# A change to a kernel

A Trainium2 kernel in raw Bass. Each change is traced through the code before it is run; then its result is given, and at the end why.

## The inputs

From the reference program:

~~~python
kernel_name = 'mk_perceiver_d1_seqx_r4_e643f4'
~~~

The reference program's inputs, by name, type and shape:

~~~text
x: float32 [32, 64, 256]
ctx_1024: float32 [32, 1601, 256]
_lenS2: int32 [32]
L0_xattn_Wk: float32 [256, 256]
L0_xattn_bk: float32 [256]
L0_xattn_Wq: float32 [256, 256]
L0_xattn_bq: float32 [256]
L0_xattn_Wv: float32 [256, 256]
L0_xattn_bv: float32 [256]
L0_attn_W_w: float32 [768, 256]
L0_attn_W_b: float32 [768]
L0_attn_proj_w: float32 [256, 256]
L0_attn_proj_b: float32 [256]
L0_attn_ln_g: float32 [256]
L0_attn_ln_b: float32 [256]
L0_attn_rpb: float32 [1023, 16]
L0_ffn_w_gate: float32 [768, 256]
L0_ffn_w_up: float32 [768, 256]
L0_ffn_w_down: float32 [256, 768]
~~~

## The kernel

This version passes the check below. Parts that the changes do not touch are left out, as marked.

~~~python
from contextlib import ExitStack
import numpy as np
import concourse.bass as bass
from concourse import mybir
ALU = mybir.AluOpType
ACT = mybir.ActivationFunctionType
AX = mybir.AxisListType
F32 = mybir.dt.float32
F16 = mybir.dt.float16
I32 = mybir.dt.int32
I16 = mybir.dt.int16
U16T = mybir.dt.uint16
P = 128
B, SQ, D, H = 32, 64, 256, 16
DH = D // H
LK = 1601
KT = D // P
ROWS = B * SQ
TILES = ROWS // P
PAIRS = H // 2
NT = -(-LK // P)
LAST = LK - (NT - 1) * P
CH = 512
HALF = 2 * CH
NCH = -(-LK // CH)
W_SCALE = 256.0
MASK = 32768.0
ROW_M, ROW_MASK, KROWS = 96, 104, 105
Q_SCALE = 0.25 / W_SCALE
LN_EPS = 1e-5
ROUND = 12582912.0
# ... lines 32 to 39 stand in the diff
    c[:, C_ID:C_ID + P] = np.eye(P)
    for a in range(2):
        c[:, C_HM + a] = (p % 32) // DH == a
        c[:, C_HQ + a] = np.where(p < ROW_M, c[:, C_HM + a], 1.0)
# ... lines 44 to 50 stand in the diff
    ("ST", 1), ("V", 1),
    ("PV", 0), ("PV", 1), ("ST", 2), ("MX", 0), ("MX", 1), ("V", 2), ("MX", 2),
    ("ST", 3), ("MX", 3), ("V", 3), ("MX", 4), ("MX", 5),
    ("PV", 2), ("PV", 3), ("ST", 4), ("MX", 6), ("MX", 7), ("V", 4), ("MX", 8),
    ("ST", 5), ("MX", 9), ("V", 5), ("MX", 10), ("MX", 11),
    ("PV", 4), ("PV", 5), ("ST", 6), ("MX", 12), ("MX", 13), ("V", 6), ("MX", 14),
# ... lines 57 to 71 left out
BANKED = ("K", "V", "MX", "MT", "OT")
# ... lines 73 to 100 left out
def cross_attention(nc, sb, ctx, dram):
    def alloc(name, shape, dt):
        return ctx.enter_context(nc.sbuf_tensor(name, shape, dt))
    def psum(name, shape):
        return ctx.enter_context(nc.psum_tensor(name, shape, F32))
    def sem(name):
        return ctx.enter_context(nc.semaphore(name))
    X, CST, STAT = sb["X"], sb["CST"], sb["STAT"]
# ... lines 109 to 111 left out
    VE, SD, VT = alloc("VE", [P, TILES], F32), alloc("SD", [P, TILES], F32), alloc("VT", [P, TILES], F32)
# ... lines 113 to 117 left out
    BK = alloc("BK", [P, KT], F32)
    BV = alloc("BV", [P, D], F32)
# ... lines 120 to 131 left out
    V = [alloc(f"V{u}", [P, NT, H, VW], F32) for u in range(2)]
# ... lines 133 to 136 left out
    MCOL = alloc("MCOL", [P, P], F32)
# ... lines 138 to 140 left out
    S_PS = [psum(f"S_PS{i}", [P, H * SQ]) for i in range(2)]
    O_PS = psum("O_PS", [P, 512])
# ... lines 143 to 147 left out
    XN = V1[:, 2500:2500 + 4 * D].rearrange("p (a d) -> p a d", a=4)
# ... lines 149 to 158 left out
    EARLY = CH // P
    LATE = 2 * EARLY + 6
# ... lines 161 to 164 left out
    mask_ready, mask_out, zeroed, constant = (sem(s) for s in ("mask_ready", "mask_out", "zeroed", "constant"))
# ... lines 166 to 174 left out
    v_ps, v_sb = sem("v_ps"), sem("v_sb")
    qs_ready = sem("qs_ready")
    mx_ps, mx_done, m_col, m_ps, m_rows = (sem(s) for s in ("mx_ps", "mx_done", "m_col", "m_ps", "m_rows"))
    s_ps, p_sb, pv_done, o_sb, o_ps, o_step = (sem(s) for s in ("s_ps", "p_sb", "pv_done", "o_sb", "o_ps", "o_step"))
    def need(eng, s, value):
        if value > 0:
            eng.wait_ge(s, value)
# ... lines 182 to 439 left out
        for dst, src in small:
# ... lines 441 to 516 left out
    def _(dve):
# ... lines 518 to 602 left out
        def normal_low(r):
            for v in (2 * r, 2 * r + 1):
                cols = slice(2 * v * P, (2 * v + 2) * P)
# ... lines 606 to 644 left out
        early, first = statistics(list(range(EARLY)), in_x0, 0)
# ... lines 646 to 662 left out
        dve.tensor_tensor(XT_LO[:, :, 0:CH], Q32[0], XT_HI[:, :, 0:CH], ALU.subtract).then_inc(q_lo0, 1)
        dve.wait_ge(in_tok, 16)
        dve.tensor_scalar(KMH, TOKI, LENP[:, 0:1], -MASK, ALU.is_ge, ALU.mult).then_inc(mask_ready, 1)
        split_w(W_RAW[2], WV_HI[:, :, :], WV_LO[:, :, :], in_wv, 6)
        late, first = statistics(list(range(EARLY, TILES)), in_x1, LATE)
# ... lines 668 to 674 left out
def deviations(dve, stat, mv, ve, sd, r, t, step, root_ready, base=0):
    for i in range(TILES):
        dve.bn_aggr(mv[:, i, :], stat[:, i, :]).then_inc(step, 1)
    dve.wait_ge(step, base + TILES)
    dve.tensor_scalar(ve, mv[:, :, 1], LN_EPS, None, ALU.add).then_inc(step, 1)
# ... lines 680 to 682 left out
INNER = 768
FT = INNER // P
WBLOCK = 32
WCOLS = INNER * D // P
WBLOCKS = WCOLS // WBLOCK
A_MAX = 32767.0
W_MAX = 7.0
TINY = 1e-12
U16 = 65536.0
CHUNKS = FT * ROWS // CH
RINGW = 5
def sem(nc, ctx, name):
    return ctx.enter_context(nc.semaphore(name))
def turned(xr, c):
# ... lines 697 to 714 stand in the diff
AGGREGATED = [10, 20, 24, 28, 30, 32]
ROOT_GUESS = 1597463007.0
MAXIMA = [(0, 4), (4, 8), (8, 10), (10, 14), (14, 16)]
def self_attention(nc, sb, ctx, dram):
    def alloc(name, shape, dt):
        return ctx.enter_context(nc.sbuf_tensor(name, shape, dt))
    def psum(name, shape):
        return ctx.enter_context(nc.psum_tensor(name, shape, F32))
    X, CST, STAT, XR, WGT, AM = sb["X"], sb["CST"], sb["STAT"], sb["XR"], sb["WGT"], sb["AM"]
    XN = alloc("XN2", [P, TILES, D], F32)
    MV = alloc("MV2", [P, TILES, 2], F32)
    VE, SD, RS, VT, VU = (alloc(s, [P, TILES], F32) for s in ("VE2", "SD2", "RS2", "VT2", "VU2"))
    WRAW = alloc("WRAW2", [P, KT, 3 * D], F32)
# ... lines 728 to 762 stand in the diff
    place = {x: at for at, x in enumerate(units)}
    def ring_of(at):
        return at % WIDE if at < len(SETUP) else at % NARROW
    def bank_of(x):
        return RINGS[ring_of(place[x])]
    def free_bank(eng, x):
        past = [y for y in units[:place[x]] if ring_of(place[y]) == ring_of(place[x])]
# ... lines 770 to 779 stand in the diff
        if value > 0:
            eng.wait_ge(s, value)
    def live(t):
        return 0 <= t < TILES
# ... lines 784 to 812 stand in the diff
    def _(pe):
        def setup(x):
            kind, r, i = x
            free_bank(pe, x)
            bank = bank_of(x)
            if kind == "TN":
                for s in range(2):
                    t = 4 * r + 2 * i + s
                    pe.wait_ge(sm["xn"], t + 1)
                    for k in range(KT):
# ... lines 823 to 844 stand in the diff
                pe.wait_ge(sm["wg_val"], 1)
                for s, o in enumerate(os):
                    last = pe.transpose(bank[:, s * P:(s + 1) * P], WN[:, (o * KT + k) * P:(o * KT + k + 1) * P], CST[:, C_ID:C_ID + P])
                last.then_inc(sm["wg_ps"], 1)
            else:
                for s in range(2):
                    t = 4 * r + 2 * i + s
                    pe.wait_ge(sm["xn3"], t + 1)
# ... lines 853 to 897 stand in the diff
                t = s - 1
                if t == 0:
                    for x in SETUP:
                        if ring_of(place[x]) >= NARROW:
                            emptied(pe, x)
# ... lines 903 to 909 stand in the diff
            setup(x)
    @block.scalar
    def _(act):
        def setup(x):
            kind, r, i = x
            bank, n = bank_of(x), number[x] + 1
            if kind == "TN":
                act.wait_ge(sm["tr_ps"], n)
                nc.scalar.activation(XR[:, r, 0, :, 2 * i * P:(2 * i + 2) * P], bank.rearrange("p (k c) -> p k c", k=KT), ACT.Copy)\
                    .then_inc(sm["xhi"], 1)
# ... lines 920 to 936 stand in the diff
                act.wait_ge(sm["wg_ps"], n)
                nc.scalar.activation(WGT[0][:, k, os[0] * P:(os[-1] + 1) * P], bank[:, 0:len(os) * P], ACT.Copy, scale=W_SCALE)\
# ... lines 939 to 975 stand in the diff
            if s == 16:
                act.wait_ge(sm["chain"], CHAIN * 2)
                normal_again(range(0, 4))
# ... lines 979 to 985 stand in the diff
        setup(ENDING[1])
        act.wait_ge(sm["chain"], CHAIN * 6)
        normal_again(range(14, 16))
        setup(ENDING[2])
    @block.gpsimd
    def _(pool):
# ... lines 992 to 1019 stand in the diff
                pool.tensor_tensor(T[:, s % 3], T[:, s % 3], MX[:, s % 2].unsqueeze(3).broadcast_to([P, PAIRS, 2, SQ]),
                                   ALU.subtract).then_inc(sm["t_sub"], 1)
            if live(s - 1):
                t = s - 1
# ... lines 1024 to 1029 stand in the diff
                pool.tensor_tensor(X[:, t:t + 4, :], X[:, t:t + 4, :], LB[:, :].unsqueeze(1).broadcast_to([P, 4, D]), ALU.add)\
                    .then_inc(sm["xb"], 1)
            for x in BESIDE.get(s, []):
                setup(x)
    @block.vector
    def _(dve):
        def setup(x):
            kind, r, i = x
            bank, n = bank_of(x), number[x] + 1
            if kind == "TN":
                cols = slice(2 * i * P, (2 * i + 2) * P)
                dve.wait_ge(sm["xhi"], n)
# ... lines 1042 to 1051 stand in the diff
                dve.wait_ge(sm["wg_hi"], n)
                dve.scalar_tensor_tensor(WGT[1][:, k, cols], bank[:, 0:len(os) * P], W_SCALE, WGT[0][:, k, cols],
                                         ALU.mult, ALU.subtract).then_inc(sm["wg_lo"], 1)
        def normal(tiles):
            for t in tiles:
# ... lines 1057 to 1087 stand in the diff
            v, t, r = VE[:, span], VU[:, span], RS[:, span]
            for i in range(lo, hi):
                dve.bn_aggr(MV[:, i, :], STAT[:, i, :]).then_inc(sm["aggr"], 1)
            dve.wait_ge(sm["aggr"], AGGREGATED[base])
            dve.tensor_scalar(v, MV[:, span, 1], LN_EPS, None, ALU.add).then_inc(sm["chain"], 1)
            dve.wait_ge(sm["chain"], n + 1)
            dve.tensor_scalar(r.bitcast(I32), v.bitcast(I32), -0.5, ROOT_GUESS, ALU.mult, ALU.add).then_inc(sm["chain"], 1)
            for e in range(3):
                dve.wait_ge(sm["chain"], n + 2 + 3 * e)
                dve.tensor_tensor(t, r, r, ALU.mult).then_inc(sm["chain"], 1)
                dve.wait_ge(sm["chain"], n + 3 + 3 * e)
                dve.scalar_tensor_tensor(t, t, -0.5, v, ALU.mult, ALU.mult).then_inc(sm["chain"], 1)
                dve.wait_ge(sm["chain"], n + 4 + 3 * e)
                dve.scalar_tensor_tensor(r, t, 1.5, r, ALU.add, ALU.mult).then_inc(sm["chain"], 1)
            dve.wait_ge(sm["chain"], n + 11)
            dve.scalar_tensor_tensor(VT[:, span], MV[:, span, 0], -1.0, r, ALU.mult, ALU.mult).then_inc(sm["chain"], 1)
            dve.wait_ge(sm["chain"], n + 12)
        def add_rows(tiles):
            for t in tiles:
                n = 2 * t
                dve.scalar_tensor_tensor(XN[:, t, :], XN[:, t, :], MV[:, t, 0:1], LG[:, :], ALU.subtract, ALU.mult).then_inc(sm["x2"], 1)
                dve.wait_ge(sm["x2"], n + 1)
                dve.wait_ge(sm["xb"], t // 4 + 1)
                dve.scalar_tensor_tensor(X[:, t, :], XN[:, t, :], RS[:, t:t + 1], X[:, t, :], ALU.mult, ALU.add).then_inc(sm["x2"], 1)
                dve.wait_ge(sm["x2"], n + 2)
                dve.bn_stats(STAT[:, t, :], X[:, t, :]).then_inc(sm["y_stat"], 1)
        def maximum(i):
            lo, hi = MAXIMA[i]
            dve.wait_ge(sm["xn3"], hi)
            dve.tensor_reduce(AM[:, 0, i:i + 1], XN[:, lo:hi, :].rearrange("p t d -> p (t d)"), AX.X, ALU.max,
                              apply_absolute_value=True).then_inc(sm["xm"], 1)
        for s in range(STEPS):
# ... lines 1120 to 1142 stand in the diff
                need(dve, sm["t_norm"], t - 1)
# ... lines 1144 to 1149 stand in the diff
                scale_rows(*NORMS[1], 2)
                add_rows(range(*NORMS[1]))
                dve.wait_ge(sm["y_stat"], 14 + 14)
                scale_rows(*NORMS[1], 3)
                maximum(0)
        maximum(1)
        dve.wait_ge(sm["y_stat"], 16 + 14)
        scale_rows(*NORMS[2], 4)
        add_rows(range(*NORMS[2]))
        dve.wait_ge(sm["y_stat"], 16 + 16)
# ... lines 1160 to 1180 left out
def feed_forward(nc, sb, ctx, dram):
    def alloc(name, shape, dt):
        return ctx.enter_context(nc.sbuf_tensor(name, shape, dt))
    def psum(name, shape):
        return ctx.enter_context(nc.psum_tensor(name, shape, F32))
    X, CST, XR, WGT, AM = sb["X"], sb["CST"], sb["XR"], sb["WGT"], sb["AM"]
    WS = alloc("WS", [P, 2, WBLOCKS], F32)
    WI = alloc("WI", [P, 2, WBLOCKS], F32)
    WUT = [alloc(f"WUT_{h}", [P, KT, INNER], F16) for h in ("HI", "LO")]
    WDT = [alloc(f"WDT_{h}", [P, FT, D], F16) for h in ("HI", "LO")]
    UR = alloc("UR", [P, ROWS // 2 + FT * ROWS], F32)
# ... lines 1192 to 1195 left out
    WN_DOWN = alloc("WN_DOWN", [P, WCOLS], F32)
# ... lines 1197 to 1206 left out
    WN = [UR[:, 0:WCOLS], WN_DOWN[:, :]]
    PARTS = UR[:, 0:FT * ROWS].bitcast(F16).rearrange("p (a f r) -> p a f r", a=2, f=FT)
# ... lines 1209 to 1211 left out
        lo = ROWS // 2 + (f - 1) * ROWS if f else 0
# ... lines 1213 to 1215 left out
    sm = {s: sem(nc, ctx, s) for s in names}
# ... lines 1217 to 1221 left out
    def groups(w):
        dst, outs, ins = weights[w]
# ... lines 1224 to 1232 left out
        for lo, hi in OUT_STORES:
# ... lines 1234 to 1237 left out
    def _(pool):
        for w in range(2):
            def wide(t):
                return t[:, w, :].unsqueeze(2).broadcast_to([P, WBLOCKS, WBLOCK])
            blk = WN[w].rearrange("p (b e) -> p b e", e=WBLOCK)
# ... lines 1243 to 1343 left out
        for lo, hi in OUT_COLS:
            nc.scalar.activation(GI[:, :, lo:hi], G[:, :, lo:hi], ACT.Copy, scale=INV[:, 4:5]).then_inc(sm["oi"], 1)
    @block.vector
    def _(dve):
# ... lines 1348 to 1411 left out
        for kind, i in UP_DVE:
# ... lines 1413 to 1431 left out
            else:
                dve.wait_ge(sm["gv"], i + 1)
                dve.tensor_reduce(AM[:, 3, i:i + 1], G[:, i, :], AX.X, ALU.max, apply_absolute_value=True).then_inc(sm["g2m"], 1)
# ... lines 1435 to 1437 left out
        for f in range(FT):
# ... lines 1439 to 1442 left out
            dve.tensor_reduce(AM[:, 4, f:f + 1], G[:, f, :], AX.X, ALU.max, apply_absolute_value=True).then_inc(sm["om"], 1)
        column(4, sm["om"], FT)
        scales(4)
        dve.tensor_scalar(SCD, SC[:, 4:5], 1 / W_SCALE, None, ALU.mult).then_inc(sm["const"], 1)
        for c, (lo, hi) in enumerate(OUT_COLS):
            dve.wait_ge(sm["oi"], c + 1)
            dve.tensor_copy(PARTS[:, 0, :, lo:hi], GI[:, :, lo:hi]).then_inc(sm["oh"], 1)
            dve.wait_ge(sm["oh"], c + 1)
            dve.tensor_tensor(PARTS[:, 1, :, lo:hi], GI[:, :, lo:hi], PARTS[:, 0, :, lo:hi], ALU.subtract).then_inc(sm["ol"], 1)
# ... lines 1452 to 1456 left out
def program(nc, out, **dram):
    with ExitStack() as top:
        kmask = nc.dram_tensor("kmask", (B, LK), F16).ap()
        sb = {"X": top.enter_context(nc.sbuf_tensor("X", [P, TILES, D], F32)),
              "CST": top.enter_context(nc.sbuf_tensor("CST", [P, C_ALL], F32)),
              "STAT": top.enter_context(nc.sbuf_tensor("STAT", [P, TILES, 6], F32))}
        dram = dict(dram, kmask=kmask, out=out)
        with ExitStack() as ctx:
            cross_attention(nc, sb, ctx, dram)
        sb["XR"] = top.enter_context(nc.sbuf_tensor("XR", [P, ROWS // CH, 2, KT, CH], F16))
        sb["WGT"] = [top.enter_context(nc.sbuf_tensor(f"WGT_{h}", [P, KT, INNER], F16)) for h in ("HI", "LO")]
        sb["AM"] = top.enter_context(nc.sbuf_tensor("AM", [P, 5, 24], F32))
        with ExitStack() as ctx:
# ... lines 1470 to 1483 stand in the diff
        x=c(np.asarray(inp["x"]).reshape(ROWS, D)),
        ctx_t=c(np.asarray(inp["ctx_1024"]).transpose(0, 2, 1)),
        lens=c(np.asarray(inp["_lenS2"]).reshape(1, B)),
# ... lines 1487 to 1496 stand in the diff
def kernel(**inputs):
    import concourse.bacc as _bacc
    from concourse.bass_utils import run_bass_kernel_spmd as _run
    nc = _bacc.Bacc("TRN2", target_bir_lowering=False, num_devices=1)
    arrays, aps = {}, {}
    for name, a in arrays_of(inputs).items():
        arrays[f"in_{name}"] = a
        aps[name] = nc.dram_tensor(f"in_{name}", a.shape, mybir.dt.from_np(a.dtype), kind="ExternalInput").ap()
    out = nc.dram_tensor("out", (ROWS, D), F32, kind="ExternalOutput").ap()
# ... lines 1506 to 1508 left out
~~~

## The check

Each version is built for the chip and then run in the instruction-level simulator with its race detector on. The run must end, and the outputs must be finite and agree with the reference within bounds. A version can fail by a data race, a semaphore race, a deadlock, NaN or inf, wrong values, a read of memory that it has not written, or a refusal by the build. The simulator fills memory that was never written with NaN and refuses most reads of bytes that still belong to an earlier tile.

## Change 1, to the kernel above

~~~diff
--- before.py
+++ after.py
@@ -32,8 +32,8 @@
 VW = DH + 1
 def chunk(c):
     return c * CH, min((c + 1) * CH, LK)
-C_ID, C_HM, C_DM, C_IQ, C_HQ, C_B1 = 0, 128, 130, 138, 202, 204
-C_ALL = C_B1 + 1
+C_ID, C_HM, C_DM, C_IQ, C_HQ = 0, 128, 130, 138, 202
+C_ALL = C_HQ + 2
 def constants():
     c = np.zeros((P, C_ALL), np.float32)
     p = np.arange(P)
@@ -44,7 +44,6 @@
     for j in range(PAIRS):
         c[ROW_M + j, C_DM + j] = -1.0
     c[:, C_IQ:C_IQ + SQ] = np.arange(SQ)
-    c[DH, C_B1] = 1.0
     return c
 SCHEDULE = [
     ("ST", 0), ("QS", 0), ("CH", 0), ("OT", 0), ("V", 0),
@@ -697,18 +696,20 @@
     return xr[:, c].rearrange("p h k r -> p (h k r)").bitcast(F32).rearrange("p (k r) -> p k r", k=KT)
 SETUP = [
     ("TN", 0, 0), ("TN", 0, 1), ("QK", 0, 0), ("QK", 0, 1), ("QK", 0, 2), ("QK", 0, 3), ("TN", 1, 0), ("TN", 1, 1),
-    ("VV", 0, 0), ("VV", 0, 1), ("QK", 1, 0), ("QK", 1, 1), ("QK", 1, 2), ("QK", 1, 3), ("WT", 0, 0), ("WT", 0, 1),
-    ("WT", 0, 2), ("WT", 0, 3), ("VV", 1, 0), ("VV", 1, 1),
+    ("VV", 0, 0), ("VV", 0, 1), ("QK", 1, 0), ("QK", 1, 1), ("QK", 1, 2), ("QK", 1, 3), ("VV", 1, 0), ("VV", 1, 1),
 ]
 BESIDE = {
-    0: [("TN", 2, 0), ("TN", 2, 1), ("QK", 2, 0)], 1: [("QK", 2, 1), ("QK", 2, 2)], 2: [("QK", 2, 3), ("VV", 2, 0)], 3: [("VV", 2, 1)],
-    4: [("TN", 3, 0), ("TN", 3, 1), ("QK", 3, 0)], 5: [("QK", 3, 1), ("QK", 3, 2)], 6: [("QK", 3, 3), ("VV", 3, 0)], 7: [("VV", 3, 1)],
+    0: [("TN", 2, 0), ("TN", 2, 1)], 1: [("QK", 2, 0), ("QK", 2, 1)], 2: [("QK", 2, 2), ("QK", 2, 3)],
+    3: [("TN", 3, 0), ("TN", 3, 1)], 4: [("QK", 3, 0), ("QK", 3, 1)], 5: [("QK", 3, 2), ("QK", 3, 3)],
+    6: [("VV", 2, 0)], 7: [("VV", 2, 1)], 8: [("WT", 0, 0), ("WT", 0, 1)], 9: [("WT", 0, 2), ("WT", 0, 3)],
+    10: [("VV", 3, 0)], 11: [("VV", 3, 1)],
     16: [("XT", 0, 0), ("XT", 0, 1)], 17: [("XT", 1, 0), ("XT", 1, 1), ("XT", 2, 0)],
 }
 ENDING = [("XT", 2, 1), ("XT", 3, 0), ("XT", 3, 1)]
 STEPS = TILES + 3
 WIDE = 4
 NARROW = 2
+RESIDUAL = {0: 0, 1: 1, 4: 2, 7: 3}
 NORMS = [(0, 10), (10, 14), (14, 16)]
 ADDED = {13: (0, 1, 2), 14: (3, 4, 5), 15: (6, 7, 8), 16: (9,)}
 CHAIN = 12
@@ -728,35 +729,35 @@
     WHI = alloc("WHI2", [P, KT, 3 * D], F16)
     WLO = alloc("WLO2", [P, KT, 3 * D], F16)
     BQK = alloc("BQK", [P, 4], F32)
-    BV, LG, LB = (alloc(s, [P, D], F32) for s in ("BV2", "LG", "LB"))
-    WP = alloc("WP", [P, 4, D], F32)
-    BIAS = alloc("BIAS", [P, PAIRS, SQ], F32)
+    BVC = alloc("BVC", [P, KT], F32)
+    BP, LG, LB = (alloc(s, [P, D], F32) for s in ("BP", "LG", "LB"))
+    WP = alloc("WP", [P, KT, D], F32)
+    BIAS = alloc("BIAS", [P, PAIRS, 2, SQ], F32)
     QK_HI = alloc("QK_HI", [P, 2, 4, CH], F16)
     QK_LO = alloc("QK_LO", [P, 2, 4, CH], F16)
     QK32 = alloc("QK32", [P, 3, CH], F32)
-    V = alloc("V2", [P, TILES, D], F32)
-    VS = alloc("VS", [P, 2, 2, D], F32)
+    V = alloc("V2", [P, 2, 8, PAIRS, 2 * DH], F32)
     SQS = alloc("SQS", [96, 2, PAIRS, CH], F16)
     KZ = alloc("KZ", [96, 2, PAIRS, 2, CH], F16)
     T = alloc("T", [P, 3, PAIRS, 2, SQ], F32)
     MX = alloc("MX2", [P, 2, PAIRS, 2], F32)
     SM = alloc("SM2", [P, 2, PAIRS, 2], F32)
     PT = alloc("PT2", [P, 2, PAIRS, P], F32)
-    OT = alloc("OT2", [P, 2, 4, P], F32)
+    OT = alloc("OT2", [P, 2, KT, P], F32)
     WS, WI = alloc("WS2", [P, WBLOCKS], F32), alloc("WI2", [P, WBLOCKS], F32)
-    WN = PT[:, :, :, :].rearrange("p u j r -> p (u j r)")[:, 0:WCOLS]
+    WN = WRAW[:, :, :].rearrange("p k n -> p (k n)")
+    ZERO = T[:, 2].rearrange("p j a k -> p (j a k)")
     S_PS = psum("S2_PS", [P, 1024])
     T_PS = psum("T2_PS", [P, 1024])
     O_PS = psum("O2_PS", [P, 512])
     Y_PS = psum("Y2_PS", [P, 512])
     R_PS = [psum(f"R2_PS{i}", [P, 512]) for i in range(2)]
     RINGS = [R_PS[0][:, :], R_PS[1][:, :], T_PS[:, 0:512], T_PS[:, 512:1024]]
-    names = ("in_w2 in_small in_wp in_wg ln2 root2 xn tr_ps xhi xlo w_hi w_lo qk_ps qk_hi qk_32 qk_lo vv_ps v_sb "
-             "vs bias_ok xb init zeroed s_ps t_a t_max t_sub t_exp t_sum t_norm p_ps pt pv ot y_ps y_sb y_stat "
+    names = ("in_w2 in_bqk in_bias in_small in_wp in_wg ln2 root2 xn tr_ps xhi xlo w_hi w_lo qk_ps qk_hi qk_32 qk_lo vv_ps v_sb "
+             "bias_ok xb zero kz0 zeroed bvc_row bp_ps bp_row xp s_ps t_a t_max t_sub t_exp t_sum t_norm p_ps pt pv ot y_ps y_sb y_stat "
              "aggr chain x2 xn3 xt_ps xt_sb xm wg_max wg_int wg_clip wg_val wg_ps wg_hi wg_lo").split()
     sm = {s: sem(nc, ctx, s) for s in names}
     stacked = [sem(nc, ctx, f"stacked{r}") for r in range(TILES // 4)]
-    N_SMALL = 5
     PARTS = 36
     units = SETUP + [x for s in range(STEPS) for x in BESIDE.get(s, [])] + ENDING
     number = {x: sum(y[0] == x[0] for y in units[:at]) for at, x in enumerate(units)}
@@ -770,10 +771,8 @@
         if past:
             emptied(eng, past[-1])
     def emptied(eng, x):
-        done = {"TN": "xlo", "QK": "qk_32", "VV": "v_sb", "WT": "wg_lo", "XT": "xt_sb"}[x[0]]
-        eng.wait_ge(sm[done], number[x] + 1)
-    def qk_rows(i):
-        return i
+        done, each = {"TN": ("xlo", 1), "QK": ("qk_32", 1), "VV": ("v_sb", 2), "WT": ("wg_lo", 1), "XT": ("xt_sb", 1)}[x[0]]
+        eng.wait_ge(sm[done], each * (number[x] + 1))
     wgroups = [(k, range(o, o + 3)) for o in range(0, FT, 3) for k in range(KT)]
     block = ctx.enter_context(nc.Block())
     def need(eng, s, value):
@@ -784,29 +783,53 @@
     @block.sync
     def _(sp):
         sp.dma_start(WRAW[:, :, :], dram["w_t"].rearrange("(k p) n -> p k n", p=P)).then_inc(sm["in_w2"], 16)
-        sp.dma_start(BQK[:, :], dram["bqk"]).then_inc(sm["in_small"], 16)
-        for tile, name in ((BV, "bv2"), (LG, "ln_g"), (LB, "ln_b")):
+        sp.dma_start(BQK[:, :], dram["bqk"]).then_inc(sm["in_bqk"], 16)
+        for w in range(2):
+            sp.dma_start(BIAS[64 * w:64 * w + 64].rearrange("p j a k -> p (j a) k"), dram["bias"]).then_inc(sm["in_bias"], 16)
+        sp.dma_start(BVC[:, :], dram["bv2"]).then_inc(sm["in_small"], 16)
+        for tile, name in ((BP, "bp"), (LG, "ln_g"), (LB, "ln_b")):
             sp.dma_start(tile[:, :], dram[name].rearrange("(a d) -> a d", a=1).broadcast_to([P, D])).then_inc(sm["in_small"], 16)
-        sp.dma_start(BIAS[:, :, :], dram["bias"]).then_inc(sm["in_small"], 16)
-        sp.dma_start(WN.rearrange("p (f d) -> p f d", f=FT), dram["w_gate"].rearrange("(f p) d -> p f d", p=P)).then_inc(sm["in_wg"], 16)
-        sp.dma_start(WP[:, :, :], dram["wp"]).then_inc(sm["in_wp"], 16)
+        sp.dma_start(WP[:, :, :], dram["wp"].rearrange("(g p) n -> p g n", p=P)).then_inc(sm["in_wp"], 16)
+        sp.wait_ge(sm["zero"], 1)
+        def zero(dst, n):
+            rows = dst.shape[0]
+            sp.dma_start(dst.rearrange("p (n z) -> p n z", n=n), ZERO[0:rows].unsqueeze(1).broadcast_to([rows, n, PAIRS * 2 * SQ]))\
+                .then_inc(sm["zeroed"], 16)
+        zero(V[:, 0].rearrange("p t j c -> p (t j c)"), 2)
         for r in range(TILES // 4):
             u = r % 2
-            sp.wait_ge(sm["qk_lo"], 4 * r + 2)
-            if r >= 2:
-                sp.wait_ge(sm["s_ps"], 4 * (r - 1))
-            for c in range(4):
-                for q, part in enumerate((QK_HI, QK_HI, QK_LO)):
+            if r == 1:
+                zero(KZ[:, 1].rearrange("p j a c -> p (j a c)").bitcast(F32), 4)
+                zero(V[:, 1].rearrange("p t j c -> p (t j c)"), 2)
+            def queries(q, part):
+                for c in range(4):
                     sp.dma_start(SQS[32 * q:32 * q + 32, u, c::4, :], part[32 * c:32 * c + 32, u, 0:2, :]).then_inc(stacked[r], 16)
-            sp.wait_ge(sm["qk_lo"], 4 * r + 4)
-            if r < 2:
-                sp.wait_ge(sm["zeroed"], r + 1)
-            for c in range(4):
-                for q, part in enumerate((QK_HI, QK_LO, QK_HI)):
+            def keys(q, part):
+                for c in range(4):
                     for a in range(2):
                         lo = 32 * q + DH * a
                         sp.dma_start(KZ[lo:lo + DH, u, c::4, a, :], part[32 * c + DH * a:32 * c + DH * a + DH, u, 2:4, :])\
                             .then_inc(stacked[r], 16)
+            sp.wait_ge(sm["qk_hi"], 4 * r + 2)
+            if r >= 2:
+                sp.wait_ge(sm["s_ps"], 4 * (r - 1))
+            queries(0, QK_HI)
+            queries(1, QK_HI)
+            sp.wait_ge(sm["qk_hi"], 4 * r + 4)
+            if r == 0:
+                sp.wait_ge(sm["kz0"], 4)
+            elif r == 1:
+                sp.wait_ge(sm["zeroed"], 32)
+            keys(0, QK_HI)
+            keys(2, QK_HI)
+            sp.wait_ge(sm["qk_lo"], 4 * r + 4)
+            queries(2, QK_LO)
+            keys(1, QK_LO)
+            if r == 1:
+                sp.wait_ge(sm["w_hi"], 1)
+                sp.wait_ge(sm["w_lo"], 1)
+                sp.dma_start(WN.rearrange("p (f d) -> p f d", f=FT), dram["w_gate"].rearrange("(f p) d -> p f d", p=P))\
+                    .then_inc(sm["in_wg"], 16)
         for r in range(TILES // 4):
             sp.wait_ge(stacked[r], 16 * PARTS)
     @block.tensor
@@ -823,22 +846,23 @@
                         last = pe.transpose(bank[:, (2 * k + s) * P:(2 * k + s + 1) * P], XN[:, t, k * P:(k + 1) * P], CST[:, C_ID:C_ID + P])
                 last.then_inc(sm["tr_ps"], 1)
             elif kind == "QK":
-                m = qk_rows(i)
                 if i == 0:
                     pe.wait_ge(sm["xlo"], 2 * r + 2)
                 if r == 0 and i == 0:
                     pe.wait_ge(sm["w_hi"], 1)
                     pe.wait_ge(sm["w_lo"], 1)
                 for e, (w, h, k) in enumerate([(w, h, k) for w, h in ((WHI, 0), (WHI, 1), (WLO, 0)) for k in range(KT)]):
-                    last = pe.matmul(bank, w[:, k, m * P:(m + 1) * P], XR[:, r, h, k, :], start=(e == 0), stop=(e == 5))
+                    last = pe.matmul(bank, w[:, k, i * P:(i + 1) * P], XR[:, r, h, k, :], start=(e == 0), stop=(e == 5))
                 last.then_inc(sm["qk_ps"], 1)
             elif kind == "VV":
                 pe.wait_ge(sm["xlo"], 2 * r + 2)
-                for s in range(2):
-                    lo = (2 * i + s) * P
+                for b in range(4):
+                    cols = slice((4 * i + b) * SQ, (4 * i + b + 1) * SQ)
                     for e, (h, w, k) in enumerate([(h, w, k) for k in range(KT) for h, w in ((0, WHI), (0, WLO), (1, WHI))]):
-                        last = pe.matmul(bank[:, s * D:(s + 1) * D], XR[:, r, h, k, lo:lo + P], w[:, k, 2 * D:3 * D],
-                                         start=(e == 0), stop=(e == 5), skip_group_check=True)
+                        for a in range(2):
+                            last = pe.matmul(bank[SQ * a:SQ * (a + 1), b * P:(b + 1) * P], XR[:, r, h, k, cols],
+                                             w[:, k, 2 * D + a * P:2 * D + (a + 1) * P], start=(e == 0), stop=(e == 5),
+                                             skip_group_check=True)
                 last.then_inc(sm["vv_ps"], 1)
             elif kind == "WT":
                 k, os = wgroups[i]
@@ -853,45 +877,48 @@
                     for k in range(KT):
                         last = pe.transpose(bank[:, (2 * k + s) * P:(2 * k + s + 1) * P], XN[:, t, k * P:(k + 1) * P], CST[:, C_ID:C_ID + P])
                 last.then_inc(sm["xt_ps"], 1)
+        def scores(t):
+            r, lo = t // 4, t % 4 * P
+            if t % 4 == 0:
+                pe.wait_ge(stacked[r], 16 * PARTS)
+            need(pe, sm["t_a"], t)
+            for j in range(PAIRS):
+                for w in range(2):
+                    cols = slice(lo + w * SQ, lo + (w + 1) * SQ)
+                    last = pe.matmul(S_PS[SQ * w:SQ * (w + 1), j * P:(j + 1) * P], SQS[0:96, r % 2, j, cols],
+                                     KZ[0:96, r % 2, j, :, cols], start=True, stop=True, skip_group_check=True)
+            last.then_inc(sm["s_ps"], 1)
+        def project(outs):
+            for g in range(KT):
+                last = pe.matmul(Y_PS[:, 0:D], outs[:, g, :], WP[:, g, :], start=(g == 0), stop=(g == KT - 1))
+            return last
         for x in SETUP:
             setup(x)
+        pe.wait_ge(sm["in_wp"], 16)
+        pe.wait_ge(sm["bvc_row"], 1)
+        project(OT[:, 0]).then_inc(sm["bp_ps"], 1)
+        scores(0)
         for s in range(STEPS):
-            if live(s):
-                r, lo = s // 4, s % 4 * P
-                if s % 4 == 0:
-                    pe.wait_ge(stacked[r], 16 * PARTS)
-                need(pe, sm["t_a"], s)
+            if live(s + 1):
+                scores(s + 1)
+            if live(s - 2):
+                t = s - 2
+                pe.wait_ge(sm["pt"], t + 1)
+                pe.wait_ge(sm["v_sb"], 2 * (t // 2 + 1))
+                need(pe, sm["ot"], t)
                 for j in range(PAIRS):
                     for w in range(2):
-                        cols = slice(lo + w * SQ, lo + (w + 1) * SQ)
-                        for a in range(2):
-                            last = pe.matmul(S_PS[SQ * a:SQ * (a + 1), (2 * j + w) * SQ:(2 * j + w + 1) * SQ], SQS[0:96, r % 2, j, cols],
-                                             KZ[0:96, r % 2, j, a, cols], start=True, stop=True, skip_group_check=True)
-                last.then_inc(sm["s_ps"], 1)
-            if live(s - 2):
-                t = s - 2
-                if t == 0:
-                    pe.wait_ge(sm["init"], 3)
-                pe.wait_ge(sm["pt"], t + 1)
-                pe.wait_ge(sm["vs"], 2 * t + 2)
-                need(pe, sm["ot"], t)
-                for w in range(2):
-                    for h in range(H):
-                        row = 32 * (h % 4)
-                        last = pe.matmul(O_PS[row:row + DH, (h // 4) * P + w * SQ:(h // 4) * P + (w + 1) * SQ],
-                                         VS[:, t % 2, w, h * DH:(h + 1) * DH],
-                                         PT[:, t % 2, h // 2, (h % 2) * SQ:(h % 2 + 1) * SQ],
-                                         start=True, stop=True, skip_group_check=True)
+                        row, col = 32 * (j % 4), j // 4 * P + w * SQ
+                        last = pe.matmul(O_PS[row:row + 32, col:col + SQ], V[:, t // 4 % 2, 2 * (t % 4) + w, j, :],
+                                         PT[:, t % 2, j, w * SQ:(w + 1) * SQ], start=True, stop=True, skip_group_check=True)
                 last.then_inc(sm["pv"], 1)
             if live(s - 3):
                 t = s - 3
                 if t == 0:
-                    pe.wait_ge(sm["in_wp"], 16)
+                    pe.wait_ge(sm["bp_row"], 1)
                 pe.wait_ge(sm["ot"], t + 1)
                 need(pe, sm["y_sb"], t)
-                for g in range(4):
-                    last = pe.matmul(Y_PS[:, 0:D], OT[:, t % 2, g, :], WP[:, g, :], start=(g == 0), stop=(g == 3))
-                last.then_inc(sm["y_ps"], 1)
+                project(OT[:, t % 2]).then_inc(sm["y_ps"], 1)
             for x in BESIDE.get(s, []):
                 setup(x)
             if live(s - 1):
@@ -903,7 +930,7 @@
                 pe.wait_ge(sm["t_norm"], t + 1)
                 need(pe, sm["pt"], t)
                 for j in range(PAIRS):
-                    last = pe.transpose(T_PS[:, j * P:(j + 1) * P], T[:, t % 3, j, :, :].rearrange("p w k -> p (w k)"),
+                    last = pe.transpose(T_PS[:, j * P:(j + 1) * P], T[:, t % 3, j, :, :].rearrange("p a k -> p (a k)"),
                                         CST[:, C_ID:C_ID + P])
                 last.then_inc(sm["p_ps"], 1)
         for x in ENDING:
@@ -920,17 +947,17 @@
                 if r == 0 and i == 1:
                     act.wait_ge(sm["in_w2"], 16)
                     nc.scalar.activation(WHI[:, :, :], WRAW[:, :, :], ACT.Copy, scale=W_SCALE).then_inc(sm["w_hi"], 1)
+                    zero_keys(3)
             elif kind == "QK":
-                m = qk_rows(i)
                 if r == 0 and i == 0:
-                    act.wait_ge(sm["in_small"], 16 * N_SMALL)
+                    act.wait_ge(sm["in_bqk"], 16)
                 act.wait_ge(sm["qk_ps"], n)
                 if r >= 2 and i == 0:
                     act.wait_ge(stacked[r - 2], 16 * PARTS)
-                nc.scalar.activation(QK_HI[:, r % 2, m, :], bank, ACT.Identity, bias=BQK[:, m:m + 1], scale=1 / W_SCALE)\
+                nc.scalar.activation(QK_HI[:, r % 2, i, :], bank, ACT.Identity, bias=BQK[:, i:i + 1], scale=1 / W_SCALE)\
                     .then_inc(sm["qk_hi"], 1)
                 need(act, sm["qk_lo"], n - 3)
-                nc.scalar.activation(QK32[:, (n - 1) % 3, :], bank, ACT.Identity, bias=BQK[:, m:m + 1], scale=1 / W_SCALE)\
+                nc.scalar.activation(QK32[:, (n - 1) % 3, :], bank, ACT.Identity, bias=BQK[:, i:i + 1], scale=1 / W_SCALE)\
                     .then_inc(sm["qk_32"], 1)
             elif kind == "WT":
                 k, os = wgroups[i]
@@ -939,37 +966,39 @@
                     .then_inc(sm["wg_hi"], 1)
             elif kind == "XT":
                 if n == 1:
-                    act.wait_ge(sm["v_sb"], TILES // 2)
+                    act.wait_ge(sm["v_sb"], TILES)
                 act.wait_ge(sm["xt_ps"], n)
                 nc.scalar.activation(turned(XR, r)[:, :, 2 * i * P:(2 * i + 2) * P], bank.rearrange("p (k c) -> p k c", k=KT), ACT.Copy)\
                     .then_inc(sm["xt_sb"], 1)
+        def zero_keys(i):
+            nc.scalar.activation(KZ[:, 0, 2 * i:2 * i + 2].rearrange("p j a c -> p (j a c)").bitcast(F32),
+                                 CST[0:96, C_HM:C_HM + 1].broadcast_to([96, 2 * CH]), ACT.Copy, scale=0.0).then_inc(sm["kz0"], 1)
         def normal_again(tiles):
             for t in tiles:
                 nc.scalar.activation(XN[:, t, :], X[:, t, :], ACT.Identity, bias=VT[:, t:t + 1], scale=RS[:, t:t + 1])\
                     .then_inc(sm["xn3"], 1)
+        nc.scalar.activation(ZERO, CST[:, C_HM:C_HM + 1].broadcast_to([P, PAIRS * 2 * SQ]), ACT.Copy, scale=0.0).then_inc(sm["zero"], 1)
         act.wait_ge(sm["ln2"], LN_ROOT)
         nc.scalar.activation(SD[:, :], VE[:, :], ACT.Sqrt).then_inc(sm["root2"], 1)
+        for i in range(3):
+            zero_keys(i)
         for x in SETUP:
             setup(x)
-        act.wait_ge(sm["init"], 3)
+        nc.scalar.activation(VU[:, 0:1], CST[:, C_HM:C_HM + 1], ACT.Exp)
         for s in range(STEPS):
             if live(s - 2):
                 t = s - 2
-                if t == 0:
-                    act.wait_ge(sm["wg_lo"], 4)
                 act.wait_ge(sm["p_ps"], t + 1)
                 need(act, sm["pv"], t - 1)
                 nc.scalar.activation(PT[:, t % 2, :, :], T_PS[:, :].rearrange("p (j r) -> p j r", j=PAIRS), ACT.Copy).then_inc(sm["pt"], 1)
                 act.wait_ge(sm["pv"], t + 1)
                 need(act, sm["y_ps"], t - 1)
-                nc.scalar.activation(OT[:, t % 2, :, :], O_PS[:, :].rearrange("p (g r) -> p g r", g=4), ACT.Copy).then_inc(sm["ot"], 1)
-            if live(s - 1):
-                t = s - 1
-                need(act, sm["pv"], t - 1)
-                act.wait_ge(sm["v_sb"], t // 2 + 1)
-                for w in range(2):
-                    rows = slice(64 * w, 64 * w + 64)
-                    nc.scalar.activation(VS[rows, t % 2, w, :], V[rows, t, :], ACT.Copy).then_inc(sm["vs"], 1)
+                if t == 0:
+                    act.wait_ge(sm["bp_ps"], 1)
+                nc.scalar.activation(OT[:, t % 2, :, :], O_PS[:, 0:D].rearrange("p (g r) -> p g r", g=KT), ACT.Copy).then_inc(sm["ot"], 1)
+            for x in BESIDE.get(s, []):
+                if x[0] != "XT":
+                    setup(x)
             if live(s):
                 act.wait_ge(sm["t_sub"], s + 1)
                 nc.scalar.activation(T[:, s % 3], T[:, s % 3], ACT.Exp, scale=1 / 16).then_inc(sm["t_exp"], 1)
@@ -979,7 +1008,8 @@
             if s == 17:
                 normal_again(range(4, 10))
             for x in BESIDE.get(s, []):
-                setup(x)
+                if x[0] == "XT":
+                    setup(x)
         act.wait_ge(sm["chain"], CHAIN * 4)
         normal_again(range(10, 14))
         setup(ENDING[0])
@@ -992,28 +1022,22 @@
         def setup(x):
             kind, r, i = x
             if kind == "QK":
-                n, m = number[x] + 1, qk_rows(i)
+                n = number[x] + 1
                 pool.wait_ge(sm["qk_32"], n)
-                pool.tensor_tensor(QK_LO[:, r % 2, m, :], QK32[:, (n - 1) % 3, :], QK_HI[:, r % 2, m, :], ALU.subtract)\
+                pool.tensor_tensor(QK_LO[:, r % 2, i, :], QK32[:, (n - 1) % 3, :], QK_HI[:, r % 2, i, :], ALU.subtract)\
                     .then_inc(sm["qk_lo"], 1)
-        pool.memset(KZ[:, 0].rearrange("p j a c -> p (j a c)").bitcast(F32), 0.0).then_inc(sm["zeroed"], 1)
-        pool.wait_ge(sm["in_small"], 16 * N_SMALL)
-        for a in range(2):
-            b = BIAS[64 * a:64 * a + 64, :, :]
-            pool.affine_select(b, b, pattern=[[0, PAIRS], [-1, SQ]], compare_op=ALU.is_ge, fill=-1e30, base=0,
+        for x in SETUP[:6]:
+            setup(x)
+        pool.wait_ge(sm["in_bias"], 32)
+        for w in range(2):
+            b = BIAS[64 * w:64 * w + 64].rearrange("p j a k -> p (j a) k")
+            pool.affine_select(b, b, pattern=[[0, H], [-1, SQ]], compare_op=ALU.is_ge, fill=-1e30, base=0,
                                channel_multiplier=1).then_inc(sm["bias_ok"], 1)
-            pool.wait_ge(sm["bias_ok"], a + 1)
+            pool.wait_ge(sm["bias_ok"], w + 1)
+        for x in SETUP[6:]:
+            setup(x)
         wide = [t[:, :].unsqueeze(2).broadcast_to([P, WBLOCKS, WBLOCK]) for t in (WI, WS)]
         blk = WN.rearrange("p (b e) -> p b e", e=WBLOCK)
-        pool.wait_ge(sm["wg_max"], 3)
-        pool.tensor_tensor(blk, blk, wide[0], ALU.mult).then_inc(sm["wg_int"], 1)
-        pool.memset(KZ[:, 1].rearrange("p j a c -> p (j a c)").bitcast(F32), 0.0).then_inc(sm["zeroed"], 1)
-        for x in SETUP[:6]:
-            setup(x)
-        pool.wait_ge(sm["wg_clip"], 2)
-        pool.tensor_tensor(blk, blk, wide[1], ALU.mult).then_inc(sm["wg_val"], 1)
-        for x in SETUP[6:]:
-            setup(x)
         for s in range(STEPS):
             if live(s):
                 pool.wait_ge(sm["t_max"], s + 1)
@@ -1024,6 +1048,18 @@
                 pool.wait_ge(sm["t_sum"], 2 * t + 2)
                 pool.tensor_tensor(T[:, t % 3], T[:, t % 3], SM[:, t % 2].unsqueeze(3).broadcast_to([P, PAIRS, 2, SQ]),
                                    ALU.mult).then_inc(sm["t_norm"], 1)
+            if s in RESIDUAL:
+                r = RESIDUAL[s]
+                pool.wait_ge(sm["bp_row"], 1)
+                pool.wait_ge(sm["tr_ps"], 2 * r + 2)
+                pool.tensor_tensor(XN[:, 4 * r:4 * r + 4, :], XN[:, 4 * r:4 * r + 4, :], BP[:, :].unsqueeze(1).broadcast_to([P, 4, D]), ALU.add)\
+                    .then_inc(sm["xp"], 1)
+            if s == 5:
+                pool.wait_ge(sm["wg_max"], 3)
+                pool.tensor_tensor(blk, blk, wide[0], ALU.mult).then_inc(sm["wg_int"], 1)
+            if s == 6:
+                pool.wait_ge(sm["wg_clip"], 2)
+                pool.tensor_tensor(blk, blk, wide[1], ALU.mult).then_inc(sm["wg_val"], 1)
             if 8 <= s < 12:
                 t = 4 * (s - 8)
                 pool.wait_ge(sm["xn"], TILES)
@@ -1042,10 +1078,17 @@
                 dve.tensor_tensor(XR[:, r, 1, :, cols], bank.rearrange("p (k c) -> p k c", k=KT), XR[:, r, 0, :, cols], ALU.subtract)\
                     .then_inc(sm["xlo"], 1)
             elif kind == "VV":
+                if i == 0:
+                    if r < 2:
+                        dve.wait_ge(sm["zeroed"], 16 if r == 0 else 48)
+                    else:
+                        dve.wait_ge(sm["pv"], 4 * (r - 1))
                 dve.wait_ge(sm["vv_ps"], n)
-                t = 4 * r + 2 * i
-                dve.scalar_tensor_tensor(V[:, t:t + 2, :], bank.rearrange("p (t d) -> p t d", t=2), 1 / W_SCALE,
-                                         BV[:, :].unsqueeze(1).broadcast_to([P, 2, D]), ALU.mult, ALU.add).then_inc(sm["v_sb"], 1)
+                for a in range(2):
+                    rows = slice(SQ * a, SQ * (a + 1))
+                    dve.tensor_scalar(V[rows, r % 2, 4 * i:4 * i + 4, :, DH * a:DH * (a + 1)],
+                                      bank[rows, :].rearrange("p (b j d) -> p b j d", b=4, j=PAIRS), 1 / W_SCALE, None, ALU.mult)\
+                        .then_inc(sm["v_sb"], 1)
             elif kind == "WT":
                 k, os = wgroups[i]
                 cols = slice(os[0] * P, (os[-1] + 1) * P)
@@ -1057,31 +1100,21 @@
                 dve.tensor_scalar(XN[:, t, :], X[:, t, :], MV[:, t, 0:1], RS[:, t:t + 1], ALU.subtract, ALU.mult).then_inc(sm["xn"], 1)
         deviations(dve, STAT, MV, VE[:, :], SD[:, :], RS[:, :], VT[:, :], sm["ln2"], sm["root2"])
         normal(range(0, 4))
-        normal(range(4, 8))
         setup(SETUP[0])
         setup(SETUP[1])
         dve.wait_ge(sm["w_hi"], 1)
         dve.scalar_tensor_tensor(WLO[:, :, :], WRAW[:, :, :], W_SCALE, WHI[:, :, :], ALU.mult, ALU.subtract).then_inc(sm["w_lo"], 1)
-        normal(range(8, TILES))
-        dve.wait_ge(sm["in_wg"], 16)
-        blk = WN.rearrange("p (b e) -> p b e", e=WBLOCK)
-        dve.tensor_reduce(WS[:, :], blk, AX.X, ALU.max, apply_absolute_value=True).then_inc(sm["wg_max"], 1)
-        dve.wait_ge(sm["wg_max"], 1)
-        dve.tensor_scalar(WS[:, :], WS[:, :], 1 / W_MAX, TINY, ALU.mult, ALU.max).then_inc(sm["wg_max"], 1)
-        dve.wait_ge(sm["wg_max"], 2)
-        dve.reciprocal(WI[:, :], WS[:, :]).then_inc(sm["wg_max"], 1)
-        dve.memset(VS[:, :, :, :], 0.0).then_inc(sm["init"], 1)
-        dve.memset(O_PS[:, P:4 * P], 0.0).then_inc(sm["init"], 1)
-        dve.tensor_copy(O_PS[:, 0:P], CST[:, C_B1:C_B1 + 1].broadcast_to([P, P])).then_inc(sm["init"], 1)
-        dve.wait_ge(sm["wg_int"], 1)
-        dve.tensor_scalar(WN, WN, ROUND, ROUND, ALU.add, ALU.subtract).then_inc(sm["wg_clip"], 1)
-        dve.wait_ge(sm["wg_clip"], 1)
-        dve.tensor_scalar(WN, WN, -W_MAX - 1, W_MAX, ALU.max, ALU.min).then_inc(sm["wg_clip"], 1)
-        dve.wait_ge(sm["bias_ok"], 2)
-        dve.tensor_scalar(BIAS[:, :, :], BIAS[:, :, :], 16.0, None, ALU.mult).then_inc(sm["bias_ok"], 1)
+        normal(range(4, TILES))
+        dve.wait_ge(sm["in_small"], 64)
+        dve.tensor_copy(OT[:, 0, :, :], BVC[:, :].unsqueeze(2).broadcast_to([P, KT, P])).then_inc(sm["bvc_row"], 1)
         for x in SETUP[2:]:
             setup(x)
+        dve.wait_ge(sm["bias_ok"], 2)
+        dve.tensor_scalar(BIAS[:, :, :, :], BIAS[:, :, :, :], 16.0, None, ALU.mult).then_inc(sm["bias_ok"], 1)
+        dve.wait_ge(sm["bp_ps"], 1)
+        dve.tensor_tensor(BP[:, :], Y_PS[:, 0:D], BP[:, :], ALU.add).then_inc(sm["bp_row"], 1)
         dve.wait_ge(sm["bias_ok"], 3)
+        blk = WN.rearrange("p (b e) -> p b e", e=WBLOCK)
         def scale_rows(lo, hi, base):
             n = CHAIN * base
             span = slice(lo, hi)
@@ -1120,23 +1153,11 @@
             if live(s):
                 dve.wait_ge(sm["s_ps"], s + 1)
                 need(dve, sm["p_ps"], s - 2)
-                dve.tensor_tensor(T[:, s % 3], S_PS[:, :].rearrange("p (j w k) -> p j w k", j=PAIRS, w=2),
-                                  BIAS[:, :, :].unsqueeze(2).broadcast_to([P, PAIRS, 2, SQ]), ALU.add).then_inc(sm["t_a"], 1)
+                dve.tensor_tensor(T[:, s % 3].rearrange("p j a k -> p (j a k)"), S_PS[:, :],
+                                  BIAS[:, :, :, :].rearrange("p j a k -> p (j a k)"), ALU.add).then_inc(sm["t_a"], 1)
                 dve.wait_ge(sm["t_a"], s + 1)
                 need(dve, sm["t_sub"], s - 1)
                 dve.tensor_reduce(MX[:, s % 2], T[:, s % 3], AX.X, ALU.max).then_inc(sm["t_max"], 1)
-            if live(s - 3):
-                t = s - 3
-                dve.wait_ge(sm["y_ps"], t + 1)
-                dve.tensor_tensor(XN[:, t, :], Y_PS[:, 0:D], XN[:, t, :], ALU.add).then_inc(sm["y_sb"], 1)
-                dve.wait_ge(sm["y_sb"], t + 1)
-                dve.bn_stats(STAT[:, t, :], XN[:, t, :]).then_inc(sm["y_stat"], 1)
-            for x in BESIDE.get(s, []):
-                setup(x)
-            if s == 13:
-                dve.wait_ge(sm["y_stat"], 11)
-                scale_rows(*NORMS[0], 0)
-            add_rows(ADDED.get(s, ()))
             if live(s - 1):
                 t = s - 1
                 dve.wait_ge(sm["t_exp"], t + 1)
@@ -1144,6 +1165,32 @@
                 dve.tensor_reduce(SM[:, t % 2], T[:, t % 3], AX.X, ALU.add).then_inc(sm["t_sum"], 1)
                 dve.wait_ge(sm["t_sum"], 2 * t + 1)
                 dve.reciprocal(SM[:, t % 2], SM[:, t % 2]).then_inc(sm["t_sum"], 1)
+            if live(s - 3):
+                t = s - 3
+                dve.wait_ge(sm["y_ps"], t + 1)
+                if t % 4 == 0:
+                    dve.wait_ge(sm["xp"], t // 4 + 1)
+                dve.tensor_tensor(XN[:, t, :], Y_PS[:, 0:D], XN[:, t, :], ALU.add).then_inc(sm["y_sb"], 1)
+                dve.wait_ge(sm["y_sb"], t + 1)
+                dve.bn_stats(STAT[:, t, :], XN[:, t, :]).then_inc(sm["y_stat"], 1)
+            for x in BESIDE.get(s, []):
+                setup(x)
+            if s == 3:
+                dve.wait_ge(sm["in_wg"], 16)
+                dve.tensor_reduce(WS[:, :], blk, AX.X, ALU.max, apply_absolute_value=True).then_inc(sm["wg_max"], 1)
+                dve.wait_ge(sm["wg_max"], 1)
+                dve.tensor_scalar(WS[:, :], WS[:, :], 1 / W_MAX, TINY, ALU.mult, ALU.max).then_inc(sm["wg_max"], 1)
+                dve.wait_ge(sm["wg_max"], 2)
+                dve.reciprocal(WI[:, :], WS[:, :]).then_inc(sm["wg_max"], 1)
+            if s == 6:
+                dve.wait_ge(sm["wg_int"], 1)
+                dve.tensor_scalar(WN, WN, ROUND, ROUND, ALU.add, ALU.subtract).then_inc(sm["wg_clip"], 1)
+                dve.wait_ge(sm["wg_clip"], 1)
+                dve.tensor_scalar(WN, WN, -W_MAX - 1, W_MAX, ALU.max, ALU.min).then_inc(sm["wg_clip"], 1)
+            if s == 13:
+                dve.wait_ge(sm["y_stat"], 11)
+                scale_rows(*NORMS[0], 0)
+            add_rows(ADDED.get(s, ()))
             if s == 16:
                 dve.wait_ge(sm["y_stat"], 14 + 10)
                 scale_rows(*NORMS[0], 1)
@@ -1470,14 +1517,11 @@
             self_attention(nc, sb, ctx, dram)
         with ExitStack() as ctx:
             feed_forward(nc, sb, ctx, dram)
-def projection_rows(w, b):
-    rows = np.zeros((4, 32, 4, D), w.dtype)
-    rows[:, :DH] = w.T.reshape(4, 4, DH, D).transpose(1, 2, 0, 3)
-    rows[0, DH, 0] = b
-    return rows.reshape(P, 4, D)
+def heads_by_parity(w):
+    return w.reshape(PAIRS, 2, DH, -1).transpose(1, 0, 2, 3).reshape(D, -1)
 def position_bias(rpb):
     index = np.arange(SQ)[None, :] - np.arange(SQ)[:, None] + SQ - 1
-    return np.ascontiguousarray(rpb[index].reshape(SQ, SQ, PAIRS, 2).transpose(3, 0, 2, 1).reshape(P, PAIRS, SQ))
+    return np.ascontiguousarray(rpb[index].reshape(SQ, SQ, H).transpose(0, 2, 1))
 def arrays_of(inp):
     c = np.ascontiguousarray
     return dict(
@@ -1487,10 +1531,10 @@
         wk_t=c(np.asarray(inp["L0_xattn_Wk"]).T), bk=c(np.asarray(inp["L0_xattn_bk"]).reshape(KT, P).T),
         wq_t=c(np.asarray(inp["L0_xattn_Wq"]).T), bq=c(np.asarray(inp["L0_xattn_bq"]).reshape(KT, P).T),
         wv_t=c(np.asarray(inp["L0_xattn_Wv"]).T), bv=c(inp["L0_xattn_bv"]),
-        w_t=c(np.asarray(inp["L0_attn_W_w"]).T),
-        bqk=c(np.asarray(inp["L0_attn_W_b"])[:2 * D].reshape(4, P).T), bv2=c(np.asarray(inp["L0_attn_W_b"])[2 * D:]),
+        w_t=c(np.concatenate([np.asarray(inp["L0_attn_W_w"])[:2 * D], heads_by_parity(np.asarray(inp["L0_attn_W_w"])[2 * D:])]).T),
+        bqk=c(np.asarray(inp["L0_attn_W_b"])[:2 * D].reshape(4, P).T), bv2=c(np.asarray(inp["L0_attn_W_b"])[2 * D:].reshape(KT, P).T),
         ln_g=c(inp["L0_attn_ln_g"]), ln_b=c(inp["L0_attn_ln_b"]),
-        wp=projection_rows(np.asarray(inp["L0_attn_proj_w"]), np.asarray(inp["L0_attn_proj_b"])), bias=position_bias(np.asarray(inp["L0_attn_rpb"])),
+        wp=c(np.asarray(inp["L0_attn_proj_w"]).T), bp=c(inp["L0_attn_proj_b"]), bias=position_bias(np.asarray(inp["L0_attn_rpb"])),
         w_up=c(inp["L0_ffn_w_up"]), w_gate=c(inp["L0_ffn_w_gate"]), w_down=c(inp["L0_ffn_w_down"]),
         cst=constants(), tok=np.arange(LK, dtype=np.float32).reshape(1, LK))
 _OUT = (B, SQ, D)
~~~

### Trace

**Step 1. The hunks.**
- Constants: `C_B1` goes.
- Schedule: WT moves from `SETUP` to `BESIDE` 8 and 9; `RESIDUAL` is new.
- Buffers: `BVC`, `BP`, `WP` [P,2,256], `BIAS` [P,8,2,64], `V` [P,2,8,8,32]. `WN` now aliases `WRAW`, and `ZERO` aliases `T[:,2]`. `VS` and `init` go. New semaphores include `in_bqk`, `in_bias`, `zero`, `kz0`, `bp_ps`, `xp`.
- `emptied`: VV counts two increments.
- SP: zeroing by DMA on `zeroed`, stacking split into HI and LO, `w_gate` load moved.
- PE: VV by parity, scores one tile early, PV with 32-wide weights, `project` for the bias.
- ACT: `zero_keys`, `ZERO`, an Exp warm-up, new step order.
- Pool: memsets gone, residual bias and gate quantisation inside steps.
- DVE: V in two halves, `OT[:,0]` fill, `BP`, new step order.
- Host: `heads_by_parity`, bias as (q, head, k).

**Step 2. Head layout.** Do the permuted V weights match the projection? The host orders V columns (a, j, d). VV puts half `a` on PSUM rows 64a..64a+63, and DVE copies it to `V[rows, r%2, 4i:4i+4, :, DH*a:DH*(a+1)]`. PV writes row 32*(j%4)+16a+d and group j//4, which is feature 32j+16a+d, head 2j+a. `WP` rows "(g p)" follow the same order. `BIAS` at (j a) is head 2j+a as well, and its rows are w*64+q, like `S_PS`. The values match.

**Step 3. PSUM groups.** Could the interleaved `a` groups clear each other? They write rows 0-63 and 64-127. The Trainium skill's PSUM page scopes a first matmul's clear to bank × the written quadrants, so the groups are independent. Block b+1's start clears bits of block b after it finished, and its data stays. The PV writes of j%4 fill all four quadrants in columns 0-255, exactly what ACT reads, so the removed `O_PS` init is not missed.

**Step 4. Projection bias.** `OT[:,0]` is filled after `in_small` 64, which is BVC, BP, LG and LB, all four. PE waits `bvc_row`, projects, and increments `bp_ps`. DVE adds into `BP` and increments `bp_row`. ACT overwrites `OT[:,0]` only after `bp_ps`; PE rewrites `Y_PS` for t=0 only after `bp_row`. Pool no longer waits `in_small` before reading `LB`, but its `bp_row` wait follows DVE's wait for 64.

**Step 5. Residual and gate reuse.** Pool adds BP to XN for r=0..3 at s=0,1,4,7 after `tr_ps` 2,4,6,8, when the transposes have read XN. DVE's t=0,4,8,12 waits `xp` 1..4. `WN` is 1536 columns, equal to `WRAW`'s 2*768; SP waits `w_hi` and `w_lo`, its two readers, before overwriting it. `wg_max` comes at DVE s=3, the integer multiply at Pool s=5, the clips at DVE s=6, `wg_val` at Pool s=6, and WT at s=8. No stage waits on a later one.

**Step 6. Progress of the step loop.** Scores(0) is issued before the loop and needs `stacked[0]`. At PE s=0, scores(1) needs `t_a` 1, from DVE s=0. At s=7, scores(8) needs `stacked[2]`; its QK units are at s=1,2 and the SP wait is `s_ps` 4. ACT at s needs `p_ps` s-1 from PE step s-1, then `pv` s-1 from PE step s, both before the setup units. DVE's sum at s needs `t_exp` from ACT step s-1. At the end, XT at s=16 needs `v_sb` 16: eight VV units times two. PV t needs 2*(t//2+1), so t=15 needs 16. V reuse: r=2 waits `pv` 4 at s=6, r=3 waits `pv` 8 at s=10; PV of t=3 and t=7 came at s=5 and s=9. No cycle appears.

**Step 7. Key bank 0.** `kz0` reaches 4: three fills before ACT's setup, the last after `WHI`. Each covers 2*2*512 fp16 = 1024 fp32, equal to the source's 2*CH. SP waits 4 before `keys(0, QK_HI)`. Closed by that wait.

**Step 8. The DMA zeros on `zeroed`.** Three DMAs raise one semaphore by 16 each:
`zero(V[:, 0]...)` before the loop, then at r=1 `zero(KZ[:, 1]..., 4)` and `zero(V[:, 1]..., 2)`, issued one after the other with no wait between. The sizes fit: V[:,0] is 2048 fp32 = 2*1024, KZ[:,1] is 4096 = 4*1024.

Waits: SP at r=1 has `sp.wait_ge(sm["zeroed"], 32)` before `keys(0, QK_HI)`; DVE waits 16 before VV(0,0) and 48 before VV(1,0).

The 48 is the full total and is sound; it also frees `T[:,2]` before the loop writes it. Is 32 sound? It is meant as V0 plus KZ1. By then V1 is also in flight. Suppose V0 has posted 16, KZ1 posts 8 and V1 posts 8: the count is 32 while half of KZ1's engines have not landed. Intervening SP waits, `qk_hi` 6 and 8, depend on PE and ACT, not on KZ1. V0's 16 alone is likewise never awaited by SP before r=1.

Does sharing the SP queue order them? The Trainium skill's DMA page says completion is not FIFO per issuing engine, and that two in-flight DMAs sharing a semaphore let a threshold pass early; it asks for one semaphore per in-flight transfer. No line here separates them.

**Step 9. What follows from it.** After a premature 32, key DMAs write KZ[:,1] while the zero DMA may still write the same bytes, so real keys could be zeroed. DVE's 16 has the same defect: SP can reach r=1 without DVE passing VV(0,0), so KZ1 and V1 increments can help meet 16 while V0 is unfinished. The neighbours avoid this: `in_bias` is waited at its total 32, `in_small` at its total 64, `stacked[r]` at 16*36, and `in_bqk` has its own semaphore.

**Step 10. Weighing.** Layout, PSUM grouping, buffer reuse and step order hold on the printed lines. The open fault is the intermediate thresholds 16 and 32 on `zeroed`, met by increments of different unordered DMAs. The wait itself is ambiguous, so the expected first report is a semaphore race, with the KZ overwrite race behind it. A pass remains possible if the simulator treats one queue's DMAs as finishing in order.

Verdict before the run: it fails with a semaphore race (chance of passing: 30 in 100).

### Result

The version failed with a semaphore race.

~~~text
SemaphoreRace: SP (I-25890) increments semaphore 183:zeroed from 16 to 32 and is not ordered after DVE (I-27933)'s wait for it >= 16, which can be met by SP (I-25849) (incremented it to 16) and also by this update: on hardware the wait may pass after either.
~~~

## Why change 1 failed

Another version passed the same check. Against the failing version (the hunks that bear on the fault; 7 others are left out):

~~~diff
--- before.py
+++ after.py
@@ -753,12 +753,14 @@
     Y_PS = psum("Y2_PS", [P, 512])
     R_PS = [psum(f"R2_PS{i}", [P, 512]) for i in range(2)]
     RINGS = [R_PS[0][:, :], R_PS[1][:, :], T_PS[:, 0:512], T_PS[:, 512:1024]]
-    names = ("in_w2 in_bqk in_bias in_small in_wp in_wg ln2 root2 xn tr_ps xhi xlo w_hi w_lo qk_ps qk_hi qk_32 qk_lo vv_ps v_sb "
-             "bias_ok xb zero kz0 zeroed bvc_row bp_ps bp_row xp s_ps t_a t_max t_sub t_exp t_sum t_norm p_ps pt pv ot y_ps y_sb y_stat "
+    names = ("in_w2 in_small in_wp in_wg ln2 root2 xn tr_ps xhi xlo w_hi w_lo qk_ps qk_hi qk_32 qk_lo vv_ps v_sb "
+             "bias_ok xb zero bp_ps bp_row xp s_ps t_a t_max t_sub t_exp t_sum t_norm p_ps pt pv ot y_ps y_sb y_stat "
              "aggr chain x2 xn3 xt_ps xt_sb xm wg_max wg_int wg_clip wg_val wg_ps wg_hi wg_lo").split()
     sm = {s: sem(nc, ctx, s) for s in names}
     stacked = [sem(nc, ctx, f"stacked{r}") for r in range(TILES // 4)]
+    zeroed = [sem(nc, ctx, f"zeroed_{s}") for s in ("first", "second")]
     PARTS = 36
+    N_SMALL = 7
     units = SETUP + [x for s in range(STEPS) for x in BESIDE.get(s, [])] + ENDING
     number = {x: sum(y[0] == x[0] for y in units[:at]) for at, x in enumerate(units)}
     place = {x: at for at, x in enumerate(units)}
@@ -783,24 +785,24 @@
     @block.sync
     def _(sp):
         sp.dma_start(WRAW[:, :, :], dram["w_t"].rearrange("(k p) n -> p k n", p=P)).then_inc(sm["in_w2"], 16)
-        sp.dma_start(BQK[:, :], dram["bqk"]).then_inc(sm["in_bqk"], 16)
+        sp.dma_start(BQK[:, :], dram["bqk"]).then_inc(sm["in_small"], 16)
         for w in range(2):
-            sp.dma_start(BIAS[64 * w:64 * w + 64].rearrange("p j a k -> p (j a) k"), dram["bias"]).then_inc(sm["in_bias"], 16)
+            sp.dma_start(BIAS[64 * w:64 * w + 64].rearrange("p j a k -> p (j a) k"), dram["bias"]).then_inc(sm["in_small"], 16)
         sp.dma_start(BVC[:, :], dram["bv2"]).then_inc(sm["in_small"], 16)
         for tile, name in ((BP, "bp"), (LG, "ln_g"), (LB, "ln_b")):
             sp.dma_start(tile[:, :], dram[name].rearrange("(a d) -> a d", a=1).broadcast_to([P, D])).then_inc(sm["in_small"], 16)
         sp.dma_start(WP[:, :, :], dram["wp"].rearrange("(g p) n -> p g n", p=P)).then_inc(sm["in_wp"], 16)
         sp.wait_ge(sm["zero"], 1)
-        def zero(dst, n):
+        def zero(dst, n, done):
             rows = dst.shape[0]
             sp.dma_start(dst.rearrange("p (n z) -> p n z", n=n), ZERO[0:rows].unsqueeze(1).broadcast_to([rows, n, PAIRS * 2 * SQ]))\
-                .then_inc(sm["zeroed"], 16)
-        zero(V[:, 0].rearrange("p t j c -> p (t j c)"), 2)
+                .then_inc(done, 16)
+        zero(V[:, 0].rearrange("p t j c -> p (t j c)"), 2, zeroed[0])
         for r in range(TILES // 4):
             u = r % 2
             if r == 1:
-                zero(KZ[:, 1].rearrange("p j a c -> p (j a c)").bitcast(F32), 4)
-                zero(V[:, 1].rearrange("p t j c -> p (t j c)"), 2)
+                zero(KZ[:, 1].rearrange("p j a c -> p (j a c)").bitcast(F32), 4, zeroed[1])
+                zero(V[:, 1].rearrange("p t j c -> p (t j c)"), 2, zeroed[1])
             def queries(q, part):
                 for c in range(4):
                     sp.dma_start(SQS[32 * q:32 * q + 32, u, c::4, :], part[32 * c:32 * c + 32, u, 0:2, :]).then_inc(stacked[r], 16)
@@ -817,9 +819,9 @@
             queries(1, QK_HI)
             sp.wait_ge(sm["qk_hi"], 4 * r + 4)
             if r == 0:
-                sp.wait_ge(sm["kz0"], 4)
+                sp.wait_ge(sm["zero"], 5)
             elif r == 1:
-                sp.wait_ge(sm["zeroed"], 32)
+                sp.wait_ge(zeroed[1], 32)
             keys(0, QK_HI)
             keys(2, QK_HI)
             sp.wait_ge(sm["qk_lo"], 4 * r + 4)
@@ -1080,7 +1082,7 @@
             elif kind == "VV":
                 if i == 0:
                     if r < 2:
-                        dve.wait_ge(sm["zeroed"], 16 if r == 0 else 48)
+                        dve.wait_ge(zeroed[r], 16 * (r + 1))
                     else:
                         dve.wait_ge(sm["pv"], 4 * (r - 1))
                 dve.wait_ge(sm["vv_ps"], n)
~~~

Three DMAs raise one semaphore by 16 each: `zero(V[:, 0]...)`, then at `r == 1` `zero(KZ[:, 1]...)` and `zero(V[:, 1]...)`. DVE waits `16 if r == 0 else 48`. The message names SP's update from 16 to 32 (likely the `KZ[:, 1]` zero) as unordered with DVE's wait for 16, which was meant for `V[:, 0]` alone. SP reaches `r == 1` after `qk_hi` 4 and `qk_lo` 4, which need DVE only up to `w_lo` 1 (it follows `xlo` 2), so DVE need not have passed `VV(0, 0)`.

Rule, from the message and the Trainium skill's DMA page: in-flight DMAs that share a semaphore can fill a threshold together, and issue order on one queue is not completion order. SP's own `wait_ge(sm["zeroed"], 32)` has the same shape with `V[:, 1]` in flight.

The repair cures it. `zeroed[0]` belongs to the first zero only. `zeroed[1]` takes the other two, and SP and DVE both wait for its total, 32. In the earlier passing kernel `zeroed` was raised by 1 by each of two Pool memsets.

A chip could be harmed (not run): DVE may write V while late zeros still land, and `keys(0, QK_HI)` may be overwritten. The first zero's long lead makes the former improbable.

The trace in hindsight. The forecast was right. Step 9 decided it: "SP can reach r=1 without DVE passing VV(0,0)" recounts correctly, and DVE's wait for 16 is the one reported. Step 8 found the shared semaphore but put SP's wait for 32 first; that second fault is real by the code, was not the one reported, and is absent from the passing version, where 32 is the whole total of `zeroed[1]`.

The sizes (2048 and 4096 fp32), `kz0` 4, `v_sb` 16 and the `pv` waits 4 and 8 recount as stated. The printed hunks of the passing version leave the layout, PSUM groups and step order of steps 2 to 6 alone and replace step 7's `kz0` wait by `zero` 5; seven hunks are not shown, so its pass supports those steps without settling them.

To carry over. When engine memsets are replaced by DMAs that count on one semaphore, check every wait for a value below the total: unless a wait orders the later DMA's issue after it or after the increments it counts, give each separately awaited DMA, or group awaited at its total, its own semaphore.
